# Bounded in-flight window for the indirect gathers and scatters, with completion semaphores regrouped into rings of eight indexed by tile

A Trainium2 kernel in raw Bass, reviewed for correctness before it was run.

## The reference

~~~python
import numpy as np
import jax
import jax.numpy as jnp
def _softmax(x, axis=-1):
    return jax.nn.softmax(x, axis=axis)
def _gelu(x):
    return jax.nn.gelu(x, approximate=True)
def _silu(x):
    return jax.nn.silu(x)
def _sigmoid(x):
    return jax.nn.sigmoid(x)
def _layernorm(x, axis=-1, eps=1e-05):
    m = jnp.mean(x, axis=axis, keepdims=True)
    v = jnp.var(x, axis=axis, keepdims=True)
    return (x - m) / jnp.sqrt(v + eps)
def _scatter_add(tgt, idx, src, axis=0):
    return tgt.at[idx].add(src)
def _segment_sum(src, seg, n):
    return jax.ops.segment_sum(src, seg, n)
kernel_name = 'mk_gnn_resnorm_d1_gnn_r64_a62aba'
def setup_inputs(seed: int=0):
    np.random.seed(seed)
    _w = jnp.asarray
    def _rec_inputs():
        import jax
        import jax.numpy as jnp
        _gk = jax.random.key(seed)
        x = -0.0003713 + 1 * jax.random.normal(jax.random.fold_in(_gk, 1), (100000, 128), jnp.float32)
        src = jax.random.randint(jax.random.fold_in(_gk, 2), (50000,), 0, 100000, jnp.int32)
        dst = jnp.minimum((100000 * jax.random.uniform(jax.random.fold_in(_gk, 3), (50000,)) ** 2.0).astype(jnp.int32), 99999)
        _o = jnp.argsort(dst, stable=True)
        src = src[_o]
        dst = dst[_o]
        edge_attr_64 = 0.000155561 + 1.00019 * jax.random.normal(jax.random.fold_in(_gk, 11), (50000, 64), jnp.float32)
        return (x, src, dst, edge_attr_64)
    x, src, dst, edge_attr_64 = _rec_inputs()
    def _L0_gnn_setup():
        import jax, jax.numpy as jnp
        import numpy as np
        N, E, D, ED = (100000, 9375, 128, 64)
        RMS_EPS = 1.1920929e-07
        DEG_POWER = 0.5
        key = jax.random.key(seed)
        ks = jax.random.split(key, 12)
        s = 0.05
        return {'x': jax.random.normal(ks[0], (N, D), jnp.float32), 'edge_index': jax.random.randint(ks[1], (2, E), 0, N, jnp.int32), 'edge_attr': jax.random.normal(ks[2], (E, ED), jnp.float32), 'W1n': jax.random.normal(ks[3], (D, D), jnp.float32) * s, 'b1n': jnp.zeros((D,), jnp.float32), 'W2n': jax.random.normal(ks[4], (D, D), jnp.float32) * s, 'b2n': jnp.zeros((D,), jnp.float32), 'W1e': jax.random.normal(ks[5], (ED, D), jnp.float32) * s, 'b1e': jnp.zeros((D,), jnp.float32), 'W2e': jax.random.normal(ks[6], (D, D), jnp.float32) * s, 'b2e': jnp.zeros((D,), jnp.float32), 'gin_eps': jnp.float32(0.0), 'rms_w': jnp.ones((D,), jnp.float32)}
    _L0_gnn_all = _L0_gnn_setup()
    _L0_gnn_in = {k: v for k, v in _L0_gnn_all.items() if k in ('W1n', 'b1n', 'W2n', 'b2n', 'W1e', 'b1e', 'W2e', 'b2e', 'gin_eps', 'rms_w')}
    del _L0_gnn_all
    return {'x': x, 'src': src, 'dst': dst, 'edge_attr_64': edge_attr_64, 'L0_gnn_W1n': _L0_gnn_in['W1n'], 'L0_gnn_b1n': _L0_gnn_in['b1n'], 'L0_gnn_W2n': _L0_gnn_in['W2n'], 'L0_gnn_b2n': _L0_gnn_in['b2n'], 'L0_gnn_W1e': _L0_gnn_in['W1e'], 'L0_gnn_b1e': _L0_gnn_in['b1e'], 'L0_gnn_W2e': _L0_gnn_in['W2e'], 'L0_gnn_b2e': _L0_gnn_in['b2e'], 'L0_gnn_gin_eps': _L0_gnn_in['gin_eps'], 'L0_gnn_rms_w': _L0_gnn_in['rms_w']}
def reference(x, src, dst, edge_attr_64, L0_gnn_W1n, L0_gnn_b1n, L0_gnn_W2n, L0_gnn_b2n, L0_gnn_W1e, L0_gnn_b1e, L0_gnn_W2e, L0_gnn_b2e, L0_gnn_gin_eps, L0_gnn_rms_w):
    import jax
    import jax.numpy as jnp
    def _L0_gnn_ref(x, edge_index, edge_attr, W1n, b1n, W2n, b2n, W1e, b1e, W2e, b2e, gin_eps, rms_w):
        import jax, jax.numpy as jnp
        import numpy as np
        N, E, D, ED = (100000, 9375, 128, 64)
        RMS_EPS = 1.1920929e-07
        DEG_POWER = 0.5
        src, dst = (edge_index[0], edge_index[1])
        n = x.shape[0]
        deg = jnp.maximum(jnp.zeros((n,), x.dtype).at[dst].add(1.0), 1.0)
        edge_weight = (deg[src] * deg[dst]) ** (-DEG_POWER)
        edge_msg = jax.nn.relu(edge_attr @ W1e + b1e) @ W2e + b2e
        messages = (x[src] + edge_msg) * edge_weight[:, None]
        agg = jax.ops.segment_sum(messages, dst, num_segments=n)
        combined = (1.0 + gin_eps) * x + agg
        h = jax.nn.relu(combined @ W1n + b1n) @ W2n + b2n
        out = h + x
        out = out * jax.lax.rsqrt(jnp.mean(out * out, axis=-1, keepdims=True) + RMS_EPS) * rms_w
        return out
    edge_index = jnp.stack([src, dst])
    x = _layernorm(x + _L0_gnn_ref(x, edge_index, edge_attr_64, L0_gnn_W1n, L0_gnn_b1n, L0_gnn_W2n, L0_gnn_b2n, L0_gnn_W1e, L0_gnn_b1e, L0_gnn_W2e, L0_gnn_b2e, L0_gnn_gin_eps, L0_gnn_rms_w), axis=-1)
    return x
_drawn_inputs = setup_inputs
def setup_inputs(seed=0):
    import zlib
    import numpy as np
    out = dict(_drawn_inputs(seed))
    spreads = {'L0_gnn_b1n': (0.0, 0.413),
     'L0_gnn_b2n': (0.0, 0.1),
     'L0_gnn_b1e': (0.0, 2.0),
     'L0_gnn_b2e': (0.0, 2.0),
     'L0_gnn_rms_w': (1.0, 0.2)}
    factors = {'edge_attr_64': 6.833, 'L0_gnn_W1e': 6.826, 'L0_gnn_W2e': 5.415}
    for name, (base, spread) in spreads.items():
        noise = np.random.default_rng([zlib.crc32(name.encode()), seed]).standard_normal(out[name].shape)
        drawn = base * np.exp(spread * noise) if base else spread * noise
        out[name] = jnp.asarray(drawn.astype(out[name].dtype))
    for name, factor in factors.items():
        out[name] = (out[name] * factor).astype(out[name].dtype)
    return out
~~~

## The kernel before

This version passed the check below.

Parts that the change does not touch are left out, as marked.

~~~python
import concourse.bass as bass
from concourse import mybir
from contextlib import ExitStack
class Count:
    def __init__(self, i, per, base, first=1):
        self.i, self.per, self.base, self.first = i, per, base, first
    def __add__(self, k):
        return Count(self.i, self.per, self.base + k, self.first)
    def __sub__(self, k):
        return Count(self.i, self.per, self.base - k, self.first)
    def __mul__(self, k):
        return Count(self.i, self.per * k, self.base * k, self.first)
    def __floordiv__(self, k):
        assert self.per % k == 0
        return Count(self.i, self.per // k, self.base // k, self.first)
    def value(self):
        return self.i * self.per + self.base if self.base >= 0 else self.i * self.per - -self.base
def build(nc, x, src, dst, edge_attr, W1n, b1n, W2n, b2n, W1e, b1e, W2e, b2e, gin_eps, rms_w, out):
    f32 = mybir.dt.float32
    bf16 = mybir.dt.bfloat16
    f16 = mybir.dt.float16
    i32 = mybir.dt.int32
    ALU = mybir.AluOpType
    ACT = mybir.ActivationFunctionType
    P = 128
    N, D = x.shape
    E, ED = edge_attr.shape
    RMS_EPS = 1.1920929e-07
    EPS_FLOOR = 1e-12
    LN_EPS = 1e-05
    TB = 4
    W = TB * P
    T = -(-E // P)
    BATCHES = -(-T // TB)
    BATCHES += BATCHES % 2
    CW = BATCHES * TB
    LAST_P = E - (P - 1) * T
    FIN_B, FIN_J = (T - 1) // TB, (T - 1) % TB
    assert 0 < LAST_P < T and FIN_B == BATCHES - 1 and FIN_J < TB - 1
    NO_NODE = 2 * N
    XS = 40
    HQ = 4
    SR = 4
    EB = 4
    DR = 4
    TEMPS = 8
    DRAIN = 7
    XN_FREE = 20
    ROWS = (P - 1) // 16 * 16
    SKIP = 1000000.0
    BIG = 65536.0
    HIGH = -(-N // P)
    HIGH += HIGH % 2
    HCH = -(-HIGH // P)
    DIGIT = 2048
    assert E < 65504 and (N + P) * 2 < 2 ** 24
    NPP = N // P
    NREM = N - NPP * P
    BN = 16
    SPB = BN // TB
    BLOCKS = -(-(NPP + 1) // BN)
    LASTC = NPP - (BLOCKS - 1) * BN
    assert 0 < LASTC < BN
    STEPS = SPB * BLOCKS
    XR, AR = 4, 4
    RR, ZR = 4, 16
    OUT_LAG = 6
    OR = 4
    SPLIT = BLOCKS - 4
    agg_d = nc.dram_tensor("agg_scratch", (N + P, D), f32)
    agg_rows = agg_d[:, :]
    with ExitStack() as ctx:
        def sb(name, shape, dt=f32):
            return ctx.enter_context(nc.sbuf_tensor(name, shape, dt))
        def sem(name):
            return ctx.enter_context(nc.semaphore(name))
        def sems(name, n):
            return [sem(f"{name}{i}") for i in range(n)]
        ident = sb("ident", [P, P])
        iota_i = sb("iota_i", [P, HIGH], i32)
        iota_h = sb("iota_h", [P, HIGH], f16)
# ... lines 82 to 102 left out
        def sb(name, shape, dt=f32):
            return early.enter_context(nc.sbuf_tensor(name, shape, dt))
        xs = sb("xs", [P, XS, TB, D])
        src_x = sb("src_x", [P, CW], i32)
        dst_x = sb("dst_x", [P, T + 2], i32)
# ... lines 108 to 121 left out
        ds = sb("ds", [P, 2, TB])
        temps = [xs[:, XS - TEMPS + k, :, :].rearrange("p j d -> p (j d)")[:, 0:T] for k in range(TEMPS)]
        gidx, far, sca_f, eqn, new, fst, start, left = temps
        gidx_i = sb("gidx_i", [P, T], i32)
# ... lines 126 to 142 left out
        def sb(name, shape, dt=f32):
            return counting.enter_context(nc.sbuf_tensor(name, shape, dt))
# ... lines 145 to 152 left out
        def sb(name, shape, dt=f32):
            return summing.enter_context(nc.sbuf_tensor(name, shape, dt))
# ... lines 155 to 160 left out
        def sb(name, shape, dt=f32):
            return early.enter_context(nc.sbuf_tensor(name, shape, dt))
# ... lines 163 to 166 left out
        sums = sb("sums", [P, 2, TB, D])
        scaled = sb("scaled", [P, SR, TB, D])
        early.close()
        def sb(name, shape, dt=f32):
            return persistent.enter_context(nc.sbuf_tensor(name, shape, dt))
# ... lines 172 to 193 left out
        ps = [ctx.enter_context(nc.psum_tensor(f"bank{i}", [P, 512], f32)) for i in range(8)]
        src_padded = sem("src_padded")
        dst_padded = sem("dst_padded")
        src_in = sem("src_in")
        dst_in = sem("dst_in")
        before_in = sem("before_in")
        wts_in = sem("wts_in")
        bias_in = sem("bias_in")
        consts = sem("consts")
        ident_s = sem("ident_s")
        ident_hot = sem("ident_hot")
        zero_set = sem("zero_set")
        agg_zeroed = sems("agg_zeroed", 1)
        dchain = sem("dchain")
        bias_ready = sem("bias_ready")
        iota_set = sem("iota_set")
        dst_set = sem("dst_set")
        dst_cols = sem("dst_cols")
        src_parts = sem("src_parts")
        src_cols = sem("src_cols")
        high_turned = sem("high_turned")
        high_ready = sem("high_ready")
        high_spread = sem("high_spread")
        high_hot = sem("high_hot")
        steps_ready = sem("steps_ready")
        counted = sem("counted")
        cnt_ready = sem("cnt_ready")
        cnt_turned = sem("cnt_turned")
        digits_ready = sem("digits_ready")
        ends_ready = sem("ends_ready")
        ends_turned = sem("ends_turned")
        lengths_ready = sem("lengths_ready")
        dd_ready = sem("dd_ready")
        dd_scaled = sem("dd_scaled")
        lists_ready = sem("lists_ready")
        ea_in = sems("ea_in", 2)
        xs_in = sems("xs_in", XS)
        highq_ready = sem("highq_ready")
        picks_ready = sem("picks_ready")
        first_counted = sem("first_counted")
        second_counted = sem("second_counted")
        first_picked = sem("first_picked")
        deg_picked = sem("deg_picked")
        deg_floored = sem("deg_floored")
        deg_ready = sem("deg_ready")
        ds_ready = sem("ds_ready")
        eaT_done = sem("eaT_done")
        eaT_ready = sem("eaT_ready")
        h_done = sem("h_done")
        h_ready = sem("h_ready")
        m_done = sem("m_done")
        msg_ready = sem("msg_ready")
        weighed = sem("weighed")
        summed = sem("summed")
        scaled_ready = sem("scaled_ready")
        scattered = sems("scattered", SR)
        fin_summed = sem("fin_summed")
        fin_scaled = sem("fin_scaled")
        fin_added = sem("fin_added")
        xn_in = sems("xn_in", XR)
        ag_in = sems("ag_in", AR)
        ag_first = sems("ag_first", SPB)
        out_sent = sems("out_sent", OR)
        cT_done = sem("cT_done")
        cT_ready = sem("cT_ready")
        hn_done = sem("hn_done")
        hn_ready = sem("hn_ready")
        o_done = sem("o_done")
        w_set = sem("w_set")
        res_ready = sem("res_ready")
        ssq_ready = sem("ssq_ready")
        rms_ready = sem("rms_ready")
        xsc_ready = sem("xsc_ready")
        q_ready = sem("q_ready")
        z_ready = sem("z_ready")
        stats_ready = sem("stats_ready")
        parts_ready = sem("parts_ready")
        between_ready = sem("between_ready")
        total_ready = sem("total_ready")
        variance_ready = sem("variance_ready")
        mean_ready = sem("mean_ready")
        spread_ready = sem("spread_ready")
        rstd_ready = sem("rstd_ready")
        fin_ready = sem("fin_ready")
        fin_last = sem("fin_last")
        offset_ready = sem("offset_ready")
        fin_dve = sem("fin_dve")
        sp_passed = sem("sp_passed")
        pool_passed = sem("pool_passed")
        pe_passed = sem("pe_passed")
        block = ctx.enter_context(nc.Block())
        def at(n):
            return n.value() if isinstance(n, Count) else n
        def need(eng, s, value):
            if isinstance(value, Count):
                assert value.per * value.first + value.base > 0
            if not (isinstance(value, int) and value <= 0):
                eng.wait_ge(s, at(value))
        def apart(eng, passed):
            eng.sem_inc(passed, 1)
        def run(eng, total, unroll, step, tail=0, head=1, peel=0, begin=0):
            rounds = total // unroll - peel
            for n in range(begin, head * unroll):
                step(n, n % unroll)
            with eng.Fori(head, rounds) as i:
                for u in range(unroll):
                    step(Count(i, unroll, u, head), u)
            for n in range(rounds * unroll, total + tail):
                step(n, n % unroll)
        def live(n, total):
            return not isinstance(n, int) or 0 <= n < total
        def block_loads(B, ring):
            return (B // ring + 1 + (isinstance(B, int) and B == BLOCKS - 1)) * 16
        def ag_landed(B, slot):
            return block_loads(B, AR) - 16 * (slot == 0)
        def place(n, u):
            return n // SPB, (u // SPB) % XR, (u // SPB) % AR, (u % SPB) * TB
        ZERO_FIRST = 8
        ZERO_AHEAD = len(agg_zeroed)
        ZERO_DMAS = BLOCKS + 2
        EA_TAIL = BATCHES - LAST_P // (EB * TB) * EB
        WEIGHTS = 8
        def ea_rows(b):
            return max(0, min(EB * TB, LAST_P - b * EB * TB))
        def ea_dmas(b):
            return 1 if ea_rows(b) == EB * TB else 3 if ea_rows(b) else 2
        def ea_loaded(b):
            if isinstance(b, Count):
                return (b // (2 * EB) + 1) * 16
            return 16 * sum(ea_dmas(k) for k in range(b // EB % 2, b // EB + 1, 2))
        def plain(b):
            return min(TB, T - 1 - b * TB)
        x_main = x[0:NPP * P, :].rearrange("(p i) d -> p i d", p=P)
        ag_main = agg_d[0:NPP * P, :].rearrange("(p i) d -> p i d", p=P)
        out_main = out[0:NPP * P, :].rearrange("(p i) d -> p i d", p=P)
        @block.sync
        def _(sp):
            sp.dma_start(src_x[:, 0:LAST_P], bass.AP(src.tensor, 0, [[T, P], [1, LAST_P]])).then_inc(src_in, 16)
            sp.wait_ge(src_padded, 1)
            sp.dma_start(src_x[0:ROWS, LAST_P:T], bass.AP(src.tensor, LAST_P, [[T, ROWS], [1, T - LAST_P]])
                         ).then_inc(src_in, 16)
            sp.dma_start(src_x[ROWS:P - 1, LAST_P:T],
                         bass.AP(src.tensor, ROWS * T + LAST_P, [[T, P - 1 - ROWS], [1, T - LAST_P]])).then_inc(src_in, 16)
            sp.wait_ge(zero_set, 1)
            def zero(first, last):
                for k in range(first, min(last, BLOCKS)):
                    c, w = k * BN, min(BN, NPP - k * BN)
                    need(sp, agg_zeroed[k % ZERO_AHEAD], 16 * (k // ZERO_AHEAD))
                    sp.dma_start(ag_main[:, c:c + w, :], zeros[:, 0:w, :]).then_inc(agg_zeroed[k % ZERO_AHEAD], 16)
            zero(0, 2)
            for o, i in ((w1e[:, :], W1e), (w2e[:, :], W2e), (w1n[:, :], W1n), (w2n[:, :], W2n),
                         (b1e_c[:, :], b1e.rearrange("(p o) -> p o", o=1)),
                         (b1n_c[:, :], b1n.rearrange("(p o) -> p o", o=1)),
                         (rms_b[:, :], rms_w.rearrange("(o d) -> o d", o=1).partition_broadcast(P)),
                         (eps1[:, :], gin_eps.rearrange("(o d) -> o d", o=1).partition_broadcast(P))):
                sp.dma_start(o, i).then_inc(wts_in, 16)
            for lo, hi in ((1, 1 + ROWS), (1 + ROWS, P)):
                sp.dma_start(dst_x[lo:hi, 0:1], bass.AP(dst.tensor, lo * T - 1, [[T, hi - lo], [1, 1]]),
                             allow_slow_non_contiguous=True).then_inc(before_in, 16)
            for k, b2 in ((0, b2e), (1, b2n)):
                sp.dma_start(bias_r[:, k, :], b2.rearrange("(o d) -> o d", o=1).partition_broadcast(3)).then_inc(bias_in, 16)
            zero(2, ZERO_FIRST)
            def edge_loads(b):
                s, first, w, v = b % 2, b * EB * TB, min(EB * TB, T - b * EB * TB), ea_rows(b)
                def rows(lo, hi, n):
                    sp.dma_start(ea[lo:hi, s, 0:n, :].rearrange("p t d -> p (t d)"),
# ... lines 360 to 362 left out
                if v == EB * TB:
                    rows(0, P, EB * TB)
                else:
                    rows(0, ROWS, w)
                    rows(ROWS, P - 1, w)
# ... lines 368 to 374 left out
            for b in range(2, -(-BATCHES // EB)):
                edge_loads(b)
            def load_block(tile, slot, whole, view, B, landed):
                if isinstance(B, int) and B == BLOCKS - 1:
                    sp.dma_start(tile[:, slot, 0:LASTC, :], view[:, B * BN:NPP, :]).then_inc(landed, 16)
                    sp.dma_start(tile[0:NREM, slot, LASTC, :], whole[NPP * P:N, :]).then_inc(landed, 16)
                else:
                    sp.dma_start(tile[:, slot, :, :], view[:, bass.ds(at(B * BN), BN), :]).then_inc(landed, 16)
            sp.wait_ge(msg_ready, BATCHES - XN_FREE)
            for B in range(XR):
# ... lines 385 to 388 left out
            def node_block(B, u):
# ... lines 390 to 397 left out
                if live(C, BLOCKS):
                    if isinstance(C, int) and C == BLOCKS - 1:
                        for k in range(SPB):
                            c, w = k * TB, min(TB, LASTC - k * TB)
                            sp.wait_ge(fin_ready, C * SPB + k + 1)
                            sp.wait_ge(fin_dve, k + 1)
                            sp.wait_ge(fin_last, C * SPB + min(k + 1, SPB - 1))
                            sp.dma_start(out_main[:, C * BN + c:C * BN + c + w, :], on[:, o, c:c + w, :]
                                         ).then_inc(out_sent[o], 16)
                        sp.dma_start(out[NPP * P:N, :], on[0:NREM, o, LASTC, :]).then_inc(out_sent[o], 16)
                    else:
                        need(sp, fin_ready, (C + 1) * SPB)
                        need(sp, fin_last, (C + 1) * SPB)
                        sp.dma_start(out_main[:, bass.ds(at(C * BN), BN), :], on[:, o, :, :]).then_inc(out_sent[o], 16)
            run(sp, BLOCKS, XR, node_block, tail=OUT_LAG, head=2)
            for o in range(OR):
                blocks = len(range(o, BLOCKS, OR))
                sp.wait_ge(out_sent[o], 16 * (blocks + SPB * int((BLOCKS - 1) % OR == o)))
        @block.gpsimd
        def _(pool):
            pool.memset(src_x[:, LAST_P:CW], 0).then_inc(src_padded, 1)
            pool.memset(ident[:, :], 0.0).then_inc(consts, 1)
            pool.memset(low_m[:, :], 1.0).then_inc(consts, 1)
            pool.memset(up_m[:, :], 1.0).then_inc(consts, 1)
            pool.iota(iota_i[:, :], pattern=[[1, HIGH]], base=0, channel_multiplier=0).then_inc(consts, 1)
            pool.wait_ge(consts, 3)
            pool.affine_select(out=ident[:, :], in_=ident[:, :], compare_op=ALU.not_equal, fill=1.0, base=0,
                               pattern=[[-1, P]], channel_multiplier=1).then_inc(ident_s, 1)
            pool.iota(high_i[:, :], pattern=[[P, HCH]], base=0, channel_multiplier=1).then_inc(consts, 1)
            pool.iota(gidx_i[:, :], pattern=[[1, T]], base=1, channel_multiplier=T).then_inc(consts, 1)
            pool.iota(fin_no_i[:, :], pattern=[[1, 1]], base=N, channel_multiplier=1).then_inc(consts, 1)
            pool.affine_select(out=low_m[:, :], in_=low_m[:, :], compare_op=ALU.is_gt, fill=0.0, base=0,
                               pattern=[[-1, P]], channel_multiplier=1).then_inc(consts, 1)
            pool.affine_select(out=up_m[:, :], in_=up_m[:, :], compare_op=ALU.is_gt, fill=0.0, base=0,
                               pattern=[[1, P]], channel_multiplier=-1).then_inc(consts, 1)
            pool.memset(ones_b[:, :], 1.0).then_inc(consts, 1)
            def gather(t):
                b, j = t // TB, t % TB
                if b == XS - TEMPS and j == 0:
                    pool.wait_ge(lists_ready, 1)
                if b >= XS and j == 0:
                    pool.wait_ge(msg_ready, b - XS + 1)
                pool.indirect_dma_start(out=xs[:, b % XS, j, :], out_offset=None, in_=x,
                                        in_offset=bass.IndirectOffsetOnAxis(ap=src_x[:, t:t + 1], axis=0)
                                        ).then_inc(xs_in[b % XS], 16)
            def scatter(t):
                b, j = t // TB, t % TB
                pool.wait_ge(scaled_ready, t + 1)
                pool.indirect_dma_start(out=agg_rows,
                                        out_offset=bass.IndirectOffsetOnAxis(ap=sca_i[:, t:t + 1], axis=0),
                                        in_=scaled[:, b % SR, j, :], in_offset=None,
                                        bounds_check=N - 1, oob_is_err=False).then_inc(scattered[b % SR], 16)
            pool.wait_ge(src_in, 48)
            ahead = XS * TB
            for t in range(ahead):
                gather(t)
            for k in range(ZERO_AHEAD):
                pool.wait_ge(agg_zeroed[k], 16 * len(range(k, ZERO_DMAS, ZERO_AHEAD)))
            beside = T - 1 - DRAIN * TB
            for t in range(T - 1):
                scatter(t)
                for g in range(t * (T - ahead) // beside, (t + 1) * (T - ahead) // beside):
                    if ahead + g < T:
                        gather(ahead + g)
            for s in range(SR):
                pool.wait_ge(scattered[s], 16 * sum(plain(b) for b in range(s, BATCHES, SR)))
            pool.wait_ge(fin_scaled, 1)
            pool.indirect_dma_start(out=agg_rows, out_offset=bass.IndirectOffsetOnAxis(ap=fin_i[:, 0:1], axis=0),
                                    in_=scaled[:, FIN_B % SR, FIN_J, :], in_offset=None, bounds_check=N + P - 1,
                                    oob_is_err=True, compute_op=ALU.add).then_inc(fin_added, 16)
            def node_step(n, u):
                m, s = n - 6, (u - 6) % 4
                if live(m, STEPS):
                    _, xsl, _, h = place(m, u - 6)
                    pool.wait_ge(rms_ready, at(m + 1))
                    need(pool, z_ready, m - 1)
                    apart(pool, pool_passed)
                    for j in range(TB):
                        last = pool.tensor_scalar(xsc[:, s % 2, j, :], xn[:, xsl, h + j, :], rms[:, s, j:j + 1], 1.0,
                                                  ALU.mult, ALU.mult)
                    last.then_inc(xsc_ready, 1)
                m, v = n - 18, (u - 18) % ZR
                if live(m, STEPS):
                    B, o, h = m // SPB, ((u - 18) // SPB) % OR, ((u - 18) % SPB) * TB
                    share = TB - 1 if not isinstance(B, int) or B < SPLIT else 2 if B < BLOCKS - 1 else 1
                    if h == 0:
                        pool.wait_ge(mean_ready, at(B + 1))
                        pool.wait_ge(rstd_ready, at(B + 1))
                        need(pool, out_sent[o], B // OR * 16)
                        apart(pool, pool_passed)
                    for j in range(share):
                        last = pool.tensor_scalar(on[:, o, h + j, :], z[:, v, j, :],
                                                  neg_mean[:, v // SPB, h + j:h + j + 1],
                                                  rstd[:, v // SPB, h + j:h + j + 1], ALU.add, ALU.mult)
                    last.then_inc(fin_ready, 1)
            run(pool, STEPS, SPB * XR, node_step, tail=18, head=3)
        @block.scalar
        def _(act):
            act.dma_start(dst_x[:, 1:LAST_P + 1], bass.AP(dst.tensor, 0, [[T, P], [1, LAST_P]])).then_inc(dst_in, 16)
# ... lines 497 to 525 left out
            run(act, BATCHES, 2, count_step)
            act.wait_ge(dst_in, 48)
            act.wait_ge(before_in, 32)
            act.activation(dst_f[:, :], dst_x[:, :], ACT.Copy).then_inc(dst_set, 1)
            act.wait_ge(lengths_ready, 2)
            act.activation(dd[:, :], length[:, :], ACT.Sqrt).then_inc(dd_ready, 1)
            act.activation(fin_dd[:, :], fin_len[:, :], ACT.Sqrt).then_inc(dd_ready, 1)
            def edge_step(b, u):
                if live(b, BATCHES):
                    act.wait_ge(eaT_done, at(b + 1))
                    need(act, h_done, b - 1)
                    act.activation(eaT[:, u % 2, :], ps[2][0:ED, :], ACT.Copy).then_inc(eaT_ready, 1)
                m, r = b - 3, (u - 3) % 2
                if live(m, BATCHES):
                    act.wait_ge(msg_ready, at(m + 1))
                    act.wait_ge(ds_ready, at(m + 1))
                    need(act, summed, (m - 1) * TB)
                    for j in range(TB):
                        last = act.activation(ps[6 + r][:, j * P:(j + 1) * P], msg[:, r, j, :], ACT.Copy,
                                              scale=ds[:, r, j:j + 1])
                    last.then_inc(weighed, 1)
                if live(b + 2, BATCHES):
                    spread_high(b + 2, (u + 2) % HQ)
                if live(b, BATCHES):
                    act.wait_ge(h_done, at(b + 1))
                    need(act, m_done, b - 1)
                    act.activation(he[:, u % 2, :], ps[3][:, :], ACT.Relu, bias=b1e_c[:, 0:1]).then_inc(h_ready, 1)
                m, r = b - 2, (u - 2) % 2
                if live(m, BATCHES):
                    act.wait_ge(deg_ready, at(m + 1))
                    act.activation(ds[:, r, :], deg[:, (u - 2) % DR, :], ACT.Sqrt).then_inc(ds_ready, 1)
                m, r, q = b - 5, (u - 5) % 2, (u - 5) % SR
                if live(m, BATCHES):
                    need(act, scattered[q], m // SR * 16 * TB)
                    for j in range(plain(m) if isinstance(m, int) else TB):
                        t = m * TB + j
                        act.wait_ge(summed, at(t + 1))
                        act.activation(scaled[:, q, j, :], sums[:, r, j, :], ACT.Copy, scale=dd[:, bass.ds(at(t), 1)]
                                       ).then_inc(scaled_ready, 1)
            act.wait_ge(dd_scaled, 1)
            act.wait_ge(wts_in, 16 * WEIGHTS)
            run(act, BATCHES, SR, edge_step, tail=5, head=3, peel=1)
            act.wait_ge(fin_summed, 1)
            act.activation(scaled[:, FIN_B % SR, FIN_J, :], ps[2][:, 0:D], ACT.Copy, scale=fin_dd[:, 0:1]
                           ).then_inc(fin_scaled, 1)
            def node_step(n, u):
                k, c = (n - 16) // SPB, ((u - 16) // SPB) % 4
                if u % SPB == 0 and live(k, BLOCKS):
                    act.wait_ge(variance_ready, at(k + 1))
                    need(act, rstd_ready, k - 1)
                    act.activation(spread[:, c % 2, :], variance[:, c % 2, :], ACT.Sqrt, bias=ln_eps[:, 0:1],
                                   scale=1.0 / D).then_inc(spread_ready, 1)
                m, v, s = n - 6, (u - 6) % ZR, (u - 6) % 4
                if live(m, STEPS):
                    act.wait_ge(ssq_ready, at(m + 1))
                    need(act, xsc_ready, m - 3)
                    act.activation(rms[:, s, :], ssq[:, v // SPB, s * TB:s * TB + TB], ACT.Sqrt, bias=rms_eps[:, 0:1],
                                   scale=1.0 / D).then_inc(rms_ready, 1)
                m, s = n - 2, (u - 2) % 2
                if live(m, STEPS):
                    act.wait_ge(cT_done, at(m + 1))
                    need(act, hn_done, m - 1)
                    act.activation(cT[:, s, :], ps[s][:, :], ACT.Copy).then_inc(cT_ready, 1)
                m, s = n - 3, (u - 3) % 2
                if live(m, STEPS):
                    act.wait_ge(hn_done, at(m + 1))
                    need(act, o_done, m - 1)
                    act.activation(hn[:, s, :], ps[2 + s][:, :], ACT.Relu, bias=b1n_c[:, 0:1]).then_inc(hn_ready, 1)
                m, v, s = n - 5, (u - 5) % ZR, (u - 5) % 4
                if live(m, STEPS):
# ... lines 596 to 603 left out
                if live(m, STEPS):
                    B, o, h = m // SPB, ((u - 20) // SPB) % OR, ((u - 20) % SPB) * TB
                    share = 1 if not isinstance(B, int) or B < SPLIT else 2 if m < STEPS - 1 else 0
                    act.wait_ge(offset_ready, at(B + 1))
                    if h == 0:
# ... lines 609 to 617 left out
        def _(dve):
# ... lines 619 to 666 left out
            def pick_column(s, q, c):
                return dve.tensor_scalar(picks[:, s, c, :], highq[:, q, :], high_no[:, c:c + 1], None, ALU.is_equal)
            def pick_columns(b):
                dve.wait_ge(highq_ready, b + 1)
# ... lines 671 to 731 left out
            link(dve.reciprocal(eps_inv[:, :], eps1[:, :]))
            dve.wait_ge(dd_ready, 2)
            dve.tensor_scalar(dd[:, :], dd[:, :], eps_inv[:, 0:1], None, ALU.mult)
            dve.tensor_scalar(fin_dd[:, :], fin_dd[:, :], eps_inv[:, 0:1], None, ALU.mult).then_inc(dd_scaled, 1)
            dve.wait_ge(src_cols, 2)
            def degree(b, j):
                if j == 0:
                    dve.wait_ge(first_counted, b + 1)
                    need(dve, ds_ready, b - DR + 1)
                if j == TB // 2:
                    dve.wait_ge(second_counted, b + 1)
                bank, c = ps[j // (TB // 2)], j % (TB // 2) * 2 * P
                return dve.scalar_tensor_tensor(picked[:, j, :, :], iota_h[:, 0:P].unsqueeze(1).to_broadcast([P, 2, P]),
                                                src_lo[:, b * TB + j:b * TB + j + 1],
                                                bank[:, c:c + 2 * P].rearrange("p (d l) -> p d l", l=P),
                                                ALU.is_equal, ALU.mult, accum_out=deg[:, b % DR, j:j + 1])
            def floor_degrees(b):
                dve.wait_ge(deg_picked, b + 1)
                dve.tensor_scalar(deg[:, b % DR, :], deg[:, b % DR, :], 1.0, None, ALU.max).then_inc(deg_floored, 1)
            def invert_degrees(b):
                dve.wait_ge(deg_floored, b + 1)
                dve.reciprocal(deg[:, b % DR, :], deg[:, b % DR, :]).then_inc(deg_ready, 1)
            def sum_tile(b, j):
                s, t = b % 2, b * TB + j
                if j == 0:
                    dve.wait_ge(weighed, b + 1)
                    need(dve, scaled_ready, (b - 1) * TB)
                need(dve, summed, t)
                dve.scalar_tensor_tensor(sums[:, s, j, :], sums[:, (s - (j == 0)) % 2, (j - 1) % TB, :],
                                         cont[:, t:t + 1], ps[6 + s][:, j * P:(j + 1) * P],
                                         ALU.mult, ALU.add).then_inc(summed, 1)
            def messages(b):
                s = b % 2
                short = 16 * (TB - 1 - FIN_J) if b == FIN_B else 0
                dve.wait_ge(xs_in[b % XS], (b // XS + 1) * 16 * TB - short)
                dve.wait_ge(m_done, b + 1)
                need(dve, weighed, b - 1)
                dve.tensor_tensor(msg[:, s, :, :].rearrange("p j d -> p (j d)"), ps[4 + s][:, :],
                                  xs[:, b % XS, :, :].rearrange("p j d -> p (j d)"), ALU.add).then_inc(msg_ready, 1)
            for b in range(BATCHES + 4):
                picking, found, mixed, adding = b + 1 < BATCHES, 0 <= b - 1 < BATCHES, 0 <= b - 2 < BATCHES, b >= 4
                if picking:
                    dve.wait_ge(highq_ready, b + 2)
                    need(dve, second_counted, b)
                for c in range(HCH):
                    if picking:
                        column = pick_column((b + 1) % 2, (b + 1) % HQ, c)
                        if c == HCH - 1:
                            column.then_inc(picks_ready, 1)
                    if found:
                        if c == 0:
                            degree(b - 1, 2)
                        if c == 1:
                            degree(b - 1, 3).then_inc(deg_picked, 1)
                        if c == 2:
                            floor_degrees(b - 1)
                        if c == 3:
                            invert_degrees(b - 1)
                    if b < BATCHES:
                        if c == 4:
                            degree(b, 0)
                        if c == 5:
                            degree(b, 1).then_inc(first_picked, 1)
                    if adding and 2 <= c < 2 + TB and (b - 4) * TB + c - 2 < T:
                        sum_tile(b - 4, c - 2)
                    if mixed and c == HCH - 1:
                        messages(b - 2)
            dve.tensor_copy(ps[6][:, :].rearrange("p (j d) -> p j d", d=D),
# ... lines 800 to 877 left out
        def _(pe):
# ... lines 879 to 911 left out
            def pick_counts(b, s, half):
                pe.wait_ge(picks_ready, at(b + 1))
                need(pe, deg_picked if half else first_picked, b)
                for j in range(TB // 2):
                    e = (half * TB // 2 + j) * P
                    for c in range(HCH):
                        last = pe.matmul(ps[half][:, j * 2 * P:(j + 1) * 2 * P], picks[:, s, c, e:e + P],
                                         digits[:, c, :, :].rearrange("p d l -> p (d l)"), start=c == 0,
                                         stop=c == HCH - 1)
                last.then_inc(second_counted if half else first_counted, 1)
            def edge_step(b, u):
                s, r = u % 2, (u - 1) % 2
                if live(b, BATCHES):
                    pe.wait_ge(ea_in[u // EB % 2], at(ea_loaded(b)))
                    need(pe, eaT_ready, b)
                    pe.wait_ge(highq_ready, at(b + 2) if live(b + 1, BATCHES) else BATCHES)
                    apart(pe, pe_passed)
                    for j in range(TB):
# ... lines 930 to 937 left out
                if live(b - 1, BATCHES):
                    need(pe, msg_ready, b - 2)
                    pe.matmul(ps[4 + r][:, :], ones_b[:, :], bias[:, 0, :, :].rearrange("p j d -> p (j d)"),
                              start=True, stop=False)
                    pe.wait_ge(h_ready, at(b))
                    for j in range(TB):
                        last = pe.matmul(ps[4 + r][:, j * P:(j + 1) * P], he[:, r, j * P:(j + 1) * P], w2e[:, :],
                                         start=False, stop=j == TB - 1)
                    last.then_inc(m_done, 1)
                if live(b, BATCHES):
# ... lines 948 to 956 left out
            pe.wait_ge(summed, T)
            pe.matmul(ps[2][:, 0:D], same[:, :], sums[:, FIN_B % 2, FIN_J, :], start=True, stop=True
                      ).then_inc(fin_summed, 1)
            def node_step(n, u):
                m, s = n - 4, (u - 4) % 2
                if live(m, STEPS):
                    need(pe, res_ready, m - 1)
                    pe.matmul(ps[4 + s][:, :], ones_b[:, :], bias[:, 1, :, :].rearrange("p j d -> p (j d)"),
                              start=True, stop=False)
                    pe.wait_ge(hn_ready, at(m + 1))
                    for j in range(TB):
                        last = pe.matmul(ps[4 + s][:, j * P:(j + 1) * P], hn[:, s, j * P:(j + 1) * P], w2n[:, :],
                                         start=False, stop=j == TB - 1)
                    last.then_inc(o_done, 1)
                m, s = n - 1, (u - 1) % 2
                if live(m, STEPS):
# ... lines 973 to 975 left out
                    for j in range(TB):
                        pe.matmul(ps[s][:, j * P:(j + 1) * P], xn[:, xsl, h + j, :], ident[:, :], is_transpose=True,
                                  start=j == 0, stop=False)
                    if isinstance(m, int) and m < SPB:
                        pe.wait_ge(ag_first[m], 16)
                    else:
                        pe.wait_ge(ag_in[asl], at(ag_landed(B, asl)))
                    for j in range(TB):
                        last = pe.matmul(ps[s][:, j * P:(j + 1) * P], ag[:, asl, h + j, :], ident[:, :],
                                         is_transpose=True, start=False, stop=j == TB - 1)
                    last.then_inc(cT_done, 1)
                m, s = n - 2, (u - 2) % 2
# ... lines 988 to 992 left out
_INS = ['x', 'src', 'dst', 'edge_attr_64', 'L0_gnn_W1n', 'L0_gnn_b1n', 'L0_gnn_W2n', 'L0_gnn_b2n', 'L0_gnn_W1e',
        'L0_gnn_b1e', 'L0_gnn_W2e', 'L0_gnn_b2e', 'L0_gnn_gin_eps', 'L0_gnn_rms_w']
def kernel(**inputs):
# ... lines 996 to 998 left out
    from concourse.bass_utils import run_bass_kernel_spmd as _run
    nc = _bacc.Bacc("TRN2", target_bir_lowering=False, num_devices=1)
    arrays, args = {}, []
    for name in _INS:
# ... lines 1003 to 1005 left out
        args.append(nc.dram_tensor(f"in_{name}", a.shape, _mybir.dt.from_np(a.dtype), kind="ExternalInput").ap())
    out = nc.dram_tensor("out_0", arrays["in_x"].shape, _mybir.dt.float32, kind="ExternalOutput").ap()
    build(nc, *args, out)
    r = _run(nc, [arrays], core_ids=[0])
    return r.results[0]["out_0"]
~~~

## The change

The kernel gathers node rows tile by tile and scatters scaled segment sums tile by tile, using indirect DMAs issued from GpSimd. This version caps the outstanding transfers at four gathers and three scatters, by waiting on the transfer issued that many tiles earlier. Completion counting moves from one semaphore per buffer slot to rings of eight indexed by tile number, with `landed(t)` giving the count that means tile `t` has arrived. The consumers on VectorE and ScalarE, and the final GpSimd drain, wait on individual tiles in the same numbering.

~~~diff
--- before.py
+++ after.py
@@ -44,8 +44,10 @@
     EB = 4
     DR = 4
     TEMPS = 8
     DRAIN = 7
+    RING = 8
+    GATHERS_OUT, SCATTERS_OUT = 4, 3
     XN_FREE = 20
     ROWS = (P - 1) // 16 * 16
     SKIP = 1000000.0
     BIG = 65536.0
@@ -226,9 +228,9 @@
         dd_ready = sem("dd_ready")
         dd_scaled = sem("dd_scaled")
         lists_ready = sem("lists_ready")
         ea_in = sems("ea_in", 2)
-        xs_in = sems("xs_in", XS)
+        xs_in = sems("xs_in", RING)
         highq_ready = sem("highq_ready")
         picks_ready = sem("picks_ready")
         first_counted = sem("first_counted")
         second_counted = sem("second_counted")
@@ -245,9 +247,9 @@
         msg_ready = sem("msg_ready")
         weighed = sem("weighed")
         summed = sem("summed")
         scaled_ready = sem("scaled_ready")
-        scattered = sems("scattered", SR)
+        scattered = sems("scattered", RING)
         fin_summed = sem("fin_summed")
         fin_scaled = sem("fin_scaled")
         fin_added = sem("fin_added")
         xn_in = sems("xn_in", XR)
@@ -320,8 +322,10 @@
         def ea_loaded(b):
             if isinstance(b, Count):
                 return (b // (2 * EB) + 1) * 16
             return 16 * sum(ea_dmas(k) for k in range(b // EB % 2, b // EB + 1, 2))
+        def landed(t):
+            return (t // RING + 1) * 16
         def plain(b):
             return min(TB, T - 1 - b * TB)
         x_main = x[0:NPP * P, :].rearrange("(p i) d -> p i d", p=P)
         ag_main = agg_d[0:NPP * P, :].rearrange("(p i) d -> p i d", p=P)
@@ -436,18 +440,22 @@
                 if b == XS - TEMPS and j == 0:
                     pool.wait_ge(lists_ready, 1)
                 if b >= XS and j == 0:
                     pool.wait_ge(msg_ready, b - XS + 1)
+                if t >= GATHERS_OUT:
+                    pool.wait_ge(xs_in[(t - GATHERS_OUT) % RING], landed(t - GATHERS_OUT))
                 pool.indirect_dma_start(out=xs[:, b % XS, j, :], out_offset=None, in_=x,
                                         in_offset=bass.IndirectOffsetOnAxis(ap=src_x[:, t:t + 1], axis=0)
-                                        ).then_inc(xs_in[b % XS], 16)
+                                        ).then_inc(xs_in[t % RING], 16)
             def scatter(t):
                 b, j = t // TB, t % TB
                 pool.wait_ge(scaled_ready, t + 1)
+                if t >= SCATTERS_OUT:
+                    pool.wait_ge(scattered[(t - SCATTERS_OUT) % RING], landed(t - SCATTERS_OUT))
                 pool.indirect_dma_start(out=agg_rows,
                                         out_offset=bass.IndirectOffsetOnAxis(ap=sca_i[:, t:t + 1], axis=0),
                                         in_=scaled[:, b % SR, j, :], in_offset=None,
-                                        bounds_check=N - 1, oob_is_err=False).then_inc(scattered[b % SR], 16)
+                                        bounds_check=N - 1, oob_is_err=False).then_inc(scattered[t % RING], 16)
             pool.wait_ge(src_in, 48)
             ahead = XS * TB
             for t in range(ahead):
                 gather(t)
@@ -458,10 +466,10 @@
                 scatter(t)
                 for g in range(t * (T - ahead) // beside, (t + 1) * (T - ahead) // beside):
                     if ahead + g < T:
                         gather(ahead + g)
-            for s in range(SR):
-                pool.wait_ge(scattered[s], 16 * sum(plain(b) for b in range(s, BATCHES, SR)))
+            for s in range(RING):
+                pool.wait_ge(scattered[s], 16 * len(range(s, T - 1, RING)))
             pool.wait_ge(fin_scaled, 1)
             pool.indirect_dma_start(out=agg_rows, out_offset=bass.IndirectOffsetOnAxis(ap=fin_i[:, 0:1], axis=0),
                                     in_=scaled[:, FIN_B % SR, FIN_J, :], in_offset=None, bounds_check=N + P - 1,
                                     oob_is_err=True, compute_op=ALU.add).then_inc(fin_added, 16)
@@ -555,11 +563,11 @@
                     act.wait_ge(deg_ready, at(m + 1))
                     act.activation(ds[:, r, :], deg[:, (u - 2) % DR, :], ACT.Sqrt).then_inc(ds_ready, 1)
                 m, r, q = b - 5, (u - 5) % 2, (u - 5) % SR
                 if live(m, BATCHES):
-                    need(act, scattered[q], m // SR * 16 * TB)
                     for j in range(plain(m) if isinstance(m, int) else TB):
                         t = m * TB + j
+                        need(act, scattered[((u - 5) * TB + j) % RING], landed(t - SR * TB))
                         act.wait_ge(summed, at(t + 1))
                         act.activation(scaled[:, q, j, :], sums[:, r, j, :], ACT.Copy, scale=dd[:, bass.ds(at(t), 1)]
                                        ).then_inc(scaled_ready, 1)
             act.wait_ge(dd_scaled, 1)
@@ -761,10 +769,10 @@
                                          cont[:, t:t + 1], ps[6 + s][:, j * P:(j + 1) * P],
                                          ALU.mult, ALU.add).then_inc(summed, 1)
             def messages(b):
                 s = b % 2
-                short = 16 * (TB - 1 - FIN_J) if b == FIN_B else 0
-                dve.wait_ge(xs_in[b % XS], (b // XS + 1) * 16 * TB - short)
+                for t in range(b * TB, min(b * TB + TB, T)):
+                    dve.wait_ge(xs_in[t % RING], landed(t))
                 dve.wait_ge(m_done, b + 1)
                 need(dve, weighed, b - 1)
                 dve.tensor_tensor(msg[:, s, :, :].rearrange("p j d -> p (j d)"), ps[4 + s][:, :],
                                   xs[:, b % XS, :, :].rearrange("p j d -> p (j d)"), ALU.add).then_inc(msg_ready, 1)
~~~

## The check

The check is the build for the chip, then a run in the instruction-level simulator with its race detector on. The run must end, and the outputs must be finite and agree with the reference within bounds. The ways it can end:

A. it passes
B. a data race: two accesses to the same memory (SBUF, PSUM or DRAM) that nothing orders, a PSUM bank conflict among them
C. a semaphore race: a wait that different increments can meet, or an increment or clear that is not ordered with a wait and can change what the wait sees
D. deadlock or hang: instructions wait on each other for ever, whether the build finds the cycle, the simulator stops, or the run times out
E. NaN or inf turns up in an output or on the way
F. wrong values: finite, but they differ from the reference by more than the check allows
G. a read of memory that was never written or still holds another tile's data, or an access out of bounds
H. the build refuses the kernel: no space, an operand or instruction that the hardware rules do not allow, or a check of the builder such as low-precision accumulation
I. the chip stops the program with an error

## The review, before the run

The numbers are T = 391, BATCHES = 98, FIN_B = 97, FIN_J = 2, SR = 4, TB = 4 and RING = 8. Plain scatters cover tiles 0 to 389, and tile 390 takes the separate final path.

**Gather ring.** Gather t waits for t-4 before it issues, so gather t-8 landed before gather t-4 was issued. Two gathers never share a semaphore in flight, and each `landed(t)` value is reached by one known increment. `messages(b)` waits for every tile of its batch. For b = 97 that is 388, 389 and 390, which replaces the old `short` correction. Reuse of `xs` slots still rests on `pool.wait_ge(msg_ready, b - XS + 1)`. Safe.

**Scatter ring.** Scatter t waits for t-3, so scatter t-8 landed long before scatter t is issued. The drain `16 * len(range(s, T - 1, RING))` sums to all 390 scatters. Safe.

**Deadlock.** The new GpSimd waits depend only on DMAs already issued by the same queue. ScalarE's tile t needs scatter t-16, which needs `scaled_ready` only up to t-15. There is no cycle.

**Count arithmetic.** In the loop, `t - 16` is Count(i, 16, (u-5)*4+j-16), and 16 divides by 8. At i = 3, u = 0, j = 0 the tile is 28, and `landed(12)` is 32, which matches 96 - 64. The assertion in `need` holds for every u. The index `((u - 5) * TB + j) % RING` equals t % 8, because the unroll is four batches. Integer tiles below 16 give values at or below zero and are skipped. Safe.

**Build.** There are 28 fewer semaphores, and the highest count on the new rings is 784. The `landed` parameter of `load_block` shadows the new helper only inside that function. No shape or dtype changes.

**Reuse of `scaled`.** For ordinary tiles, slot [m % 4, j] was last read by scatter t-16, and that exact tile is now awaited. The one writer outside this loop is the final tile:

`act.activation(scaled[:, FIN_B % SR, FIN_J, :], ps[2][:, 0:D], ACT.Copy, scale=fin_dd[:, 0:1])`

This writes slot [1, 2]. Its previous occupant is tile 93*4+2 = 374, read by scatter 374.

The old code ran `need(act, scattered[q], m // SR * 16 * TB)` at m = 97, which is `scattered[1]` >= 1536. That covered all four tiles of batch 93, including 374.

The new wait sits inside `for j in range(plain(m) ...)`, and `plain(97)` is 2. ScalarE therefore waits only for `landed(372)` on semaphore 4 and `landed(373)` on semaphore 5. Scatter 374 counts on semaphore 6 and is never awaited by ScalarE for this write.

Indirect paths do not close the gap:
- Knowing that 373 landed says nothing about 374, since three scatters may be outstanding.
- `fin_summed` comes from PE after `summed` reaches T. VectorE's waits lead to `scaled_ready` (ScalarE itself), PE results and `xs_in`.
- The last gather is issued after scatter 361, since 231 gathers are spread over 362 scatters. It orders no scatter after 361.
- GpSimd's full drain precedes its `fin_scaled` wait, but ScalarE does not wait for that drain before writing.

ScalarE's write and the DMA read of the same SBUF slot are therefore unordered. In practice scatter 374 has probably finished by then, so the values would likely come out right. A detector that credits a wait only with the increments its threshold needs would report the pair. One that credits everything counted so far could miss it if scatter 381 had already raised semaphore 5.

**Numerics, DRAM and PSUM.** Arithmetic, target rows and banks are untouched. The final accumulate still follows the full drain.

The place deserving least trust is the `fin_scaled` write against scatter 374.

Chances: A 23%, B 64%, C 6%, D 2%, E 0.5%, F 1.5%, G 1%, H 1.5%, I 0.5%.

Forecast: B.

## The result

The version failed with a data race.

~~~text
RaceCondition: Single-core race (core 0)
WRITE(scaled) without proper synchronization with prior op READ(scaled) that updates scattered6 to 752, but this WRITE only waited on scattered6 >= 736. The prior op is SDMA packets on SWDGE queue 0 (qPoolDynamic) engines 0,1,2,3,4,5,6,7,8,9,10,11,12,13,14,15 (#765 on engine 0).
Prior Instruction I-3905 :  PL DMACopy out=[dt.float32@agg_scratch_set:[[128, 100128], [1, 128]]] in=[dt.float32@scaled_set+768:[[2048, 128], [1, 128]], dt.int32@sca_i_set+374:[[391, 128], [1, 1]], R[Pool_val_99999_3903]] queue=qPoolDynamic mode=Copy oob_is_err=False cce_op=AluOpType.bypass single_packet=False ant_dge_precooked=False  update:S[scattered6]+=16
Current Instruction I-5632 : ACT Activation wait:S[fin_summed]>=1 out=[dt.float32@scaled_set+768:[[2048, 128], [1, 128]]] in=[dt.float32@bank2_set:[[512, 128], [1, 128]], 0, dt.float32@fin_dd_set:[[1, 128], [1, 1]], 0] func=ActivationFunctionType.Copy  update:S[fin_scaled]++1
~~~

## The repair

A later version passed the same check. Against the failing version:

~~~diff
--- before.py
+++ after.py
@@ -568,18 +568,19 @@
                         t = m * TB + j
                         need(act, scattered[((u - 5) * TB + j) % RING], landed(t - SR * TB))
                         act.wait_ge(summed, at(t + 1))
                         act.activation(scaled[:, q, j, :], sums[:, r, j, :], ACT.Copy, scale=dd[:, bass.ds(at(t), 1)]
                                        ).then_inc(scaled_ready, 1)
             act.wait_ge(dd_scaled, 1)
             act.wait_ge(wts_in, 16 * WEIGHTS)
             run(act, BATCHES, SR, edge_step, tail=5, head=3, peel=1)
             act.wait_ge(fin_summed, 1)
+            act.wait_ge(scattered[(T - 1 - SR * TB) % RING], landed(T - 1 - SR * TB))
             act.activation(scaled[:, FIN_B % SR, FIN_J, :], ps[2][:, 0:D], ACT.Copy, scale=fin_dd[:, 0:1]
                            ).then_inc(fin_scaled, 1)
             def node_step(n, u):
                 k, c = (n - 16) // SPB, ((u - 16) // SPB) % 4
                 if u % SPB == 0 and live(k, BLOCKS):
                     act.wait_ge(variance_ready, at(k + 1))
                     need(act, rstd_ready, k - 1)
                     act.activation(spread[:, c % 2, :], variance[:, c % 2, :], ACT.Sqrt, bias=ln_eps[:, 0:1],
                                    scale=1.0 / D).then_inc(spread_ready, 1)
~~~

## Why

**The fault.** Slot `scaled[:, 1, 2, :]` is written for the last time by the final tile, outside the edge loop. Nothing orders that write after the scatter that still reads the slot.

The writer is `act.activation(scaled[:, FIN_B % SR, FIN_J, :], ps[2][:, 0:D], ACT.Copy, scale=fin_dd[:, 0:1]`. With T = 391, FIN_B is 97 and FIN_J is 2. The slot is therefore [1, 2], at element 1*512 + 2*128 = 768 of a partition, which is the message's `scaled_set+768`.

The slot's previous occupant is tile 93*4 + 2 = 374, the message's `sca_i_set+374`. Scatter 374 counts on `scattered[374 % 8]`, which is `scattered6`, and its landing brings that semaphore to (46 + 1)*16 = 752.

**How the ordering was lost.** Before the change, ScalarE ran `need(act, scattered[q], m // SR * 16 * TB)` once per batch. At m = 97 that was `scattered[1]` >= 24*64 = 1536. All four tiles of batches 1, 5, ..., 93 had then landed, tile 374 among them. The final write had no scatter wait of its own and relied on this one.

The change put a per-tile wait inside `for j in range(plain(m) if isinstance(m, int) else TB):`. `plain(97)` is min(4, 390 - 388) = 2, so batch 97 waits only for tiles 372 and 373, on `scattered4` and `scattered5`. Tile 390, the one that reuses the slot of 374, never passes through the loop.

ScalarE's last wait on `scattered6` is for tile 382 (batch 95, j = 2). It asks for `landed(366)` = (45 + 1)*16 = 736, the figure in the message.

The wait on `fin_summed` does not help. It comes through `pe.wait_ge(summed, T)`, and in the lines shown that chain reaches no wait on scatter 374. GpSimd's drain over the ring precedes its own `fin_scaled` wait, but ScalarE does not wait for that drain.

**The repair.** It adds one line before the final activation: `act.wait_ge(scattered[(T - 1 - SR * TB) % RING], landed(T - 1 - SR * TB))`. T - 1 - 16 is 374, so this waits for `scattered6` >= 752, exactly the count the message asked for.

This is a cure, because the semaphore reaches 752 only when scatter 374 has landed. The next scatter on `scattered6` is 382. GpSimd issues it after scatter 377, and scatter 377 waits for `landed(374)`. No later increment can stand in for the missing one.

It adds no deadlock. Scatter 374 needs `scaled_ready` >= 375, which ScalarE signals before its final write in code order. The diff has no other changed line, and the later version passed.

**What is not settled.** The evidence does not say whether the bytes were actually overwritten too early in the failing run. The message printed is the detector's alone and shows no comparison of outputs. Restoring a whole-batch wait at batch 97 would also order the write (not run).

## On a chip

It could do harm: a scatter that has not yet read the slot would send the final tile's values to the rows listed for tile 374, giving wrong sums without any error. This rests on the code, which has no wait between the two, and on the Trainium skill's page on DMA, which says that only the full completion count tells that a DMA is done. How often the timing would go wrong on a chip is not shown.

## The review in hindsight

The review was right in cause and letter. The deciding step was to list the writers of `scaled` and find "The one writer outside this loop is the final tile". It then compared the old 1536 at m = 97 with the two waits that `plain(97)` leaves. It also closed the indirect routes through `fin_summed`, the last gather and the GpSimd drain. Tile 374 and semaphore 6 match the tool's message.

One sentence is not backed by the code: "In practice scatter 374 has probably finished by then". ScalarE's write of tile 389 waits for no scatter later than 373, and the window allows scatter 374 to be in flight at that moment. In the lines shown, VectorE's sum of tile 390 needs `scaled_ready` of only 384. So `fin_summed` can already be set when scatter 373 lands, and the final write can follow closely. That remark, and the thought that the detector might credit increments beyond the threshold, may lie behind the 23% left on A. The message shows the detector comparing thresholds: 736 waited, 752 needed.

## What to carry to other kernels

When a wait on a whole batch or slot is split into waits on single tiles, list every writer of the guarded buffer, including epilogue writers outside the loop that relied on the coarse wait. Work out the last, partial batch with numbers: a wait inside a shortened loop does not run for the tiles left out. For each such writer, name the tile that last used the slot and find the wait that reaches its exact count on its exact semaphore, and check that no other transfer in flight on that semaphore can fill that count.
